# A change to a kernel

A Trainium2 kernel in Tile. Each change is traced through the code before it is run; then its result is given, and at the end why.

## The inputs

From the reference program:

~~~python
kernel_name = 'mk_cond_resid_d2_seqx_r2_c85c95'
~~~

The reference program's inputs, by name, type and shape:

~~~text
x: float32 [8, 512, 512]
cond_1024: float32 [8, 512]
L0_cond_base_layer: float32 [512, 512]
L0_cond_w1: float32 [512, 512]
L0_cond_b1: float32 [512]
L0_cond_w2: float32 [512, 8192]
L0_cond_b2: float32 [8192]
L0_cond_ln_g: float32 [512]
L0_cond_ln_b: float32 [512]
L1_cond_router_W: float32 [1024, 8]
L1_cond_router_bias: float32 [8]
L1_cond_w1: float32 [512, 1024]
L1_cond_w3: float32 [512, 1024]
L1_cond_w2: float32 [1024, 512]
L1_cond_W1e: float32 [8, 512, 512]
L1_cond_W2e: float32 [8, 512, 512]
~~~

## The kernel

This version passes the check below. Lines that stand in the diff are not repeated here, as marked.

~~~python
from contextlib import ExitStack
import concourse.bass as bass
import concourse.tile as tile
from concourse import mybir
from concourse.masks import make_identity
from concourse._compat import with_exitstack
F32 = mybir.dt.float32
F16 = mybir.dt.float16
I32 = mybir.dt.int32
U32 = mybir.dt.uint32
AF = mybir.ActivationFunctionType
ALU = mybir.AluOpType
AX = mybir.AxisListType
P = 128
D = 512
NB = 8
NT = 32
NE = 8
# ... lines 19 to 25 stand in the diff
SXA = 64.0
SH = 64.0
SW = 1024.0
SZ = 4.0
SG = 0.25
PASSES = ((0, 0), (0, 1), (1, 0))
@with_exitstack
def cond_resid_kernel(
    ctx: ExitStack,
    tc: tile.TileContext,
    x: bass.AP,
    cond: bass.AP,
    base_layer: bass.AP,
    c_w1: bass.AP,
    c_b1: bass.AP,
    c_w2: bass.AP,
    c_b2: bass.AP,
    ln_g: bass.AP,
    ln_b: bass.AP,
    router_W: bass.AP,
    router_bias: bass.AP,
    s_w1: bass.AP,
    s_w3: bass.AP,
    s_w2: bass.AP,
    W1e: bass.AP,
    W2e: bass.AP,
    out: bass.AP,
):
    nc = tc.nc
    PSUM = bass.MemoryType.PSUM
    xf = x.flatten_outer_dims()
    cst = ctx.enter_context(tc.tile_pool(name="cst", bufs=1, side="left"))
# ... lines 58 to 65 stand in the diff
    def split(hi, lo, src, scale):
        nc.scalar.activation(hi, src, AF.Copy, scale=scale)
        nc.vector.scalar_tensor_tensor(lo, src, scale, hi, op0=ALU.mult, op1=ALU.subtract)
    identF = cst.tile([P, P], F32, name="identF")
    make_identity(nc, identF)
    identH = cst.tile([P, P], F16, name="identH")
    nc.vector.tensor_copy(identH, identF)
    iotaF = cst.tile([P, P], F32, name="iotaF")
    iotaH = cst.tile([P, P], F16, name="iotaH")
    tokF = cst.tile([P, NT], F32, name="tokF")
    ones = cst.tile([P, P], F16, name="ones")
    nc.vector.memset(ones, 1.0)
    tri = cst.tile([P, P], F16, name="tri")
    nc.gpsimd.affine_select(
        out=tri, in_=ones, compare_op=ALU.is_gt, fill=0.0, base=0, pattern=[[1, P]], channel_multiplier=-1
    )
    bias8 = cst.tile([P, NE], F32, name="bias8")
    s_all = cst.tile([P, NT, NE], F32, name="s_all")
    idf = cst.tile([P, NT, 2], F32, name="idf")
    r16 = cst.tile([P, 4, 16], F16, name="r16")
    tb = cst.tile([P, NB, NE], F32, name="tb")
    sl = cst.tile([P, 2, NT], U32, name="sl")
# ... lines 88 to 105 stand in the diff
        nc.vector.tensor_copy(iotaF, iotaI)
        nc.vector.tensor_copy(iotaH, iotaI)
        tokI = p12.tile([P, NT], I32, tag="sz", bufs=2, name="tokI")
        nc.gpsimd.iota(tokI, pattern=[[P, NT]], base=-2048, channel_multiplier=1)
# ... lines 110 to 116 stand in the diff
        rwsb = p12.tile([P, 8, NE], F32, name="rwsb")
        b2sb = p12.tile([P, 2, 4, RANK], F32, name="b2sb")
        with nc.allow_non_contiguous_dma(reason="small vectors"):
# ... lines 120 to 126 stand in the diff
            for i in range(2):
                c = 2 * h + i
                nc.vector.scalar_tensor_tensor(
                    st[:, i, c * P : (c + 1) * P],
                    identF,
                    2.0,
                    st[:, i, c * P : (c + 1) * P],
                    op0=ALU.mult,
                    op1=ALU.add,
                )
# ... lines 137 to 163 stand in the diff
                    )
                    n += 1
        def base_block(b):
            for t in range(4):
                po = bank(("p1", "p3")[t % 2], 1, f"pb{b}_{t}")
                base_mm(po, b, t, True)
                nc.scalar.activation(y0_of(b, t), po, AF.Copy, scale=1.0 / (SX * SBASE))
        x_block(0)
        stats = p12.tile([NB, 6], F32, name="stats")
        nc.vector.bn_stats(stats, cond_sb)
        mv = p12.tile([NB, 2], F32, name="mv")
        nc.vector.bn_aggr(mv, stats)
        ve = p12.tile([NB, 1], F32, name="ve")
        nc.vector.tensor_scalar_add(ve, mv[:, 1:2], LN_EPS)
        rec = p12.tile([NB, 1], F32, name="rec")
        nc.vector.reciprocal(rec, ve)
        rs0 = p12.tile([NB, 1], F32, name="rs0")
        nc.scalar.activation(rs0, rec, AF.Sqrt)
        tn = p12.tile([NB, 1], F32, name="tn")
        nc.vector.tensor_mul(tn, rs0, rs0)
        nc.vector.tensor_mul(tn, tn, ve)
        nc.vector.tensor_scalar(tn, tn, -0.5, 1.5, op0=ALU.mult, op1=ALU.add)
        rs = p12.tile([NB, 1], F32, name="rs")
        nc.vector.tensor_mul(rs, rs0, tn)
        ae = p12.tile([NB, D], F32, tag="x2", bufs=2, name="ae")
        nc.vector.tensor_scalar(ae, cond_sb, mv[:, 0:1], rs, op0=ALU.subtract, op1=ALU.mult)
        nc.vector.tensor_mul(ae, ae, gb[:, 0, :])
        nc.vector.tensor_add(ae, ae, gb[:, 1, :])
        cT = p12.tile([P, 2, 4, NB], F32, name="cT")
        pct = bank("py", 4, "pct", (P, 2, 4, NB))
        for i, src in enumerate((ae, cond_sb)):
            for c in range(4):
                nc.tensor.transpose(pct[:, i, c, :], src[:, c * P : (c + 1) * P], identF[:NB, :NB])
# ... lines 197 to 203 stand in the diff
            for i in range(2):
                for c in range(4):
                    nc.tensor.matmul(
                        pht[:, 2 * h + i, :],
                        st[:, c, i * P : (i + 1) * P],
                        cT[:, 0, c, :],
                        start=(c == 0),
                        stop=(c == 3),
                    )
        hF = p12.tile([P, 4, NB], F32, name="hF")
        for j in range(4):
            nc.scalar.activation(hF[:, j, :], pht[:, j, :], AF.Gelu, bias=b1sb[:, j : j + 1])
        h16 = p12.tile([P, 4, 16], F16, name="h16")
        split(h16[:, :, 0:8], h16[:, :, 8:16], hF, SH)
        with nc.allow_non_contiguous_dma(reason="small vectors"):
            nc.sync.dma_start(rwsb, router_W.rearrange("(c p) e -> p c e", p=P))
            nc.sync.dma_start(b2sb, c_b2.rearrange("(a c p r) -> p a c r", a=2, p=P, r=RANK))
        nc.sync.dma_start(bias8, router_bias[None, :].to_broadcast([P, NE]))
        split(r16[:, :, 0:8], r16[:, :, 8:16], rwsb[:, 0:4, :], SW)
        ptl = bank("py", 4, "ptl", (NB, NE))
        for c in range(4):
            nc.tensor.matmul(
                ptl, cT[:, 1, c, :], rwsb[:, 4 + c, :], start=(c == 0), stop=(c == 3)
            )
        tl = p12.tile([NB, NE], F32, name="tl")
        nc.vector.tensor_copy(tl, ptl)
        tld = p12.tile([NB, NB, NE], F32, name="tld")
        nc.vector.tensor_tensor(
            tld,
            tl[:, None, :].to_broadcast([NB, NB, NE]),
            identF[:NB, :NB, None].to_broadcast([NB, NB, NE]),
            op=ALU.mult,
        )
        ones8 = p12.tile([NB, P], F32, name="ones8")
        nc.vector.memset(ones8, 1.0)
        ptb = bank("py", 4, "ptb", (P, NB, NE))
        nc.tensor.matmul(ptb, ones8, tld, start=True, stop=True)
        nc.vector.tensor_copy(tb, ptb)
# ... lines 242 to 257 stand in the diff
                    nc.tensor.matmul(
                        pxw[a][:, ch, r, :],
                        wh[:, hw, :].rearrange("p (d r) -> p r d", r=RANK)[:, r, :],
                        h16[:, kc, :],
                        start=(ch == 0 and kc == 0 and r == 0 and hw == 0),
                        stop=(ch == 3 and kc == 3 and r == RANK - 1 and hw == 1),
                        skip_group_check=True,
                    )
        def w2_end(a):
            xr = p12.tile([P, 4 * RANK, NB], F32, tag="x2", bufs=2, name=f"xr{a}")
            nc.vector.tensor_reduce(
                xr, pxw[a].rearrange("p c r (h b) -> p (c r) b h", h=2), AX.X, ALU.add
            )
            nc.vector.scalar_tensor_tensor(
                xab[a],
                xr,
                1.0 / (SH * SW),
                b2sb[:, a].rearrange("p c r -> p (c r)")[:, :, None].to_broadcast([P, 4 * RANK, NB]),
                op0=ALU.mult,
                op1=ALU.add,
            )
            v = xab[a].rearrange("p (c r) b -> p b c r", c=4)
            dst = (xap, xbp)[a]
            hi = dst[:, :, :, 0:8]
            nc.scalar.activation(hi, v, AF.Copy, scale=SXA)
            lo = dst[:, :, :, 8:16] if a == 0 else dst[:, :, :, 64:72]
            for c in range(4):
                nc.vector.scalar_tensor_tensor(
                    lo[:, :, c], v[:, :, c], SXA, hi[:, :, c], op0=ALU.mult, op1=ALU.subtract
                )
            if a == 0:
                for g in (32, 64):
                    nc.vector.tensor_copy(dst[:, :, :, g : g + 16], dst[:, :, :, 0:16])
            else:
                for g in (8, 32, 40):
                    nc.vector.tensor_copy(dst[:, :, :, g : g + 8], hi)
                nc.vector.tensor_copy(dst[:, :, :, 72:80], lo)
                for b in range(NB):
                    pt = bank("tr", 2, f"xbtp{b}", (96, 4, P), F16)
                    for c in range(4):
# ... lines 298 to 305 stand in the diff
                    if n == 15:
                        w2_end(0)
                    if n == 31:
# ... lines 309 to 320 stand in the diff
            k = SZ / (SX * SXA)
            nc.scalar.activation(sz, pz, AF.Copy, scale=k)
            nc.vector.scalar_tensor_tensor(
                sz[32:64, :], pz[32:64, :], k, sz[32:64, :], op0=ALU.mult, op1=ALU.subtract
            )
# ... lines 326 to 332 stand in the diff
                    base_mm(po, b, t, False)
# ... lines 334 to 367 stand in the diff
                lg,
                1.0 / SW,
                tb[:, b : b + 1, :].to_broadcast([P, 4, NE]),
# ... lines 371 to 390 stand in the diff
                split(dst[:, 0, c, :], dst[:, 1, c, :], st, SW)
            else:
                f = 2 * (n - 8)
                sv = st.rearrange("p (f o) -> p f o", f=2)
                nc.sync.dma_start(
# ... lines 396 to 410 stand in the diff
        return p3.tile(list(shape), dtype, tag=tag, bufs=bufs, name=name)
    def dispatch():
        A = wtile("hT", 3, "dA", (P, 2, 256))
        B = wtile("hT", 3, "dB", (P, 2, 256))
# ... lines 415 to 420 stand in the diff
            nc.vector.tensor_tensor(
                te(C[:, k, :]),
                iotaF[:, None, 0:NE].to_broadcast([P, NT, NE]),
                idf[:, :, k : k + 1].to_broadcast([P, NT, NE]),
                op=ALU.is_equal,
            )
        nc.vector.tensor_add(C[:, 2, :], C[:, 0, :], C[:, 1, :])
        pd = bank("tr", 2, "pd", (P, 2, 256))
        nc.tensor.matmul(pd[:, 0, :], tri, C[:, 2, :], start=True, stop=True)
        nc.tensor.matmul(pd[:, 1, :], ones, C[:, 2, :], start=True, stop=True)
        nc.vector.tensor_copy(et(cn), te(pd[:, 1, :]).rearrange("p t e -> p e t"))
        nc.vector.tensor_tensor_scan(sc, cn, cn, 0.0, op0=ALU.add, op1=ALU.max)
        d8 = cst.tile([P, 6, NE], F32, name="d8")
        send, ne, nt, tinc, adj = (d8[:, i, :] for i in range(5))
        nc.vector.tensor_copy(send, et(sc)[:, :, NT - 1])
        nc.vector.tensor_copy(ne[:, 0:1], send[:, 0:1])
        nc.vector.tensor_tensor(ne[:, 1:], send[:, 1:], send[:, : NE - 1], op=ALU.subtract)
        n8 = cst.tile([P, NE], I32, name="n8")
        nc.vector.tensor_scalar_add(n8, ne, 127.0)
        nc.vector.tensor_single_scalar(n8, n8, 7, op=ALU.logical_shift_right)
        nc.vector.tensor_copy(nt, n8)
        nc.vector.tensor_tensor_scan(tinc, nt, nt, 0.0, op0=ALU.add, op1=ALU.max)
        nc.vector.tensor_tensor(adj, tinc, nt, op=ALU.subtract)
        nc.vector.scalar_tensor_tensor(adj, adj, 128.0, ne, op0=ALU.mult, op1=ALU.add)
        nc.vector.tensor_tensor(adj, adj, send, op=ALU.subtract)
        nc.vector.tensor_tensor(sc, sc, cn, op=ALU.subtract)
        nc.vector.tensor_tensor(
            et(sc), et(sc), adj[:, :, None].to_broadcast([P, NE, NT]), op=ALU.add
        )
# ... lines 450 to 456 stand in the diff
        for k in range(2):
            nc.vector.tensor_tensor(tmp, slm, C[:, k, :], op=ALU.mult)
            nc.vector.tensor_reduce(slf[:, k, :], te(tmp), AX.X, ALU.add)
        nc.vector.tensor_copy(sl, slf)
        nc.vector.tensor_single_scalar(qr[:, 0], sl, 7, op=ALU.logical_shift_right)
        nc.vector.tensor_single_scalar(qr[:, 1], sl, 127, op=ALU.bitwise_and)
        nc.vector.tensor_copy(qrf, qr)
        cmp = (
            B[0:1].rearrange("p a b -> p (a b)").bitcast(F16)[:, : NSLOT * NE]
        ).rearrange("p (j e) -> p j e", e=NE)
        nc.vector.tensor_tensor(
            cmp,
            iotaF[0:1, 0:NSLOT, None].to_broadcast([1, NSLOT, NE]),
            tinc[0:1, None, :].to_broadcast([1, NSLOT, NE]),
            op=ALU.is_ge,
        )
        ef = C[0:1, 3, :].bitcast(F32)[:, :NSLOT]
        nc.vector.tensor_reduce(ef, cmp, AX.X, ALU.add)
        nc.vector.tensor_scalar_min(eidx, ef, float(NE - 1))
# ... lines 476 to 484 stand in the diff
                    qrf[:, 0, k, t : t + 1],
                    tokF[:, t : t + 1],
                    op0=ALU.is_equal,
                    op1=ALU.mult,
                )
                nc.tensor.matmul(
                    pa, rt, qt, start=(t == 0 and k == 0), stop=(t == NT - 1 and k == 1)
                )
        nc.vector.tensor_scalar_add(ids, pa, 2048.0)
        for k in range(2):
            nc.vector.tensor_tensor(
                tmp, s_all.rearrange("p t e -> p (t e)"), C[:, k, :], op=ALU.mult
            )
            nc.vector.tensor_reduce(sk[:, k, :], te(tmp), AX.X, ALU.add)
        nc.vector.tensor_add(den[:, 0], sk[:, 0], sk[:, 1])
        nc.vector.tensor_scalar_add(den[:, 1], den[:, 0], 1e-9)
        nc.vector.reciprocal(den[:, 2], den[:, 1])
        nc.vector.tensor_single_scalar(den[:, 1], den[:, 0], 1e-9, op=ALU.is_gt)
        nc.vector.tensor_scalar(den[:, 3], den[:, 1], -0.5, 0.5, op0=ALU.mult, op1=ALU.add)
        nc.vector.tensor_mul(den[:, 2], den[:, 2], den[:, 1])
        for k in range(2):
# ... lines 506 to 625 stand in the diff
                    start=(n == 0),
# ... lines 627 to 677 stand in the diff
    "L0_cond_base_layer",
    "L0_cond_w1",
    "L0_cond_b1",
    "L0_cond_w2",
    "L0_cond_b2",
    "L0_cond_ln_g",
    "L0_cond_ln_b",
    "L1_cond_router_W",
    "L1_cond_router_bias",
    "L1_cond_w1",
    "L1_cond_w3",
    "L1_cond_w2",
    "L1_cond_W1e",
    "L1_cond_W2e",
]
_OUTS = [((NT * P, D), "float32")]
def kernel(**inputs):
    import numpy as _np
    import concourse.bacc as _bacc
    import concourse.tile as _tile
    from concourse import mybir as _mybir
    from concourse.bass_utils import run_bass_kernel_spmd as _run
    nc = _bacc.Bacc("TRN2", target_bir_lowering=False, num_devices=1)
    arrays, args = {}, []
    for name in _INS:
        a = _np.ascontiguousarray(inputs[name])
        arrays[f"in_{name}_dram"] = a
        args.append(
            nc.dram_tensor(
                f"in_{name}_dram", a.shape, _mybir.dt.from_np(a.dtype), kind="ExternalInput"
            ).ap()
        )
    for i, (shape, dtype) in enumerate(_OUTS):
        dt = _mybir.dt.from_np(_np.dtype(dtype))
        args.append(nc.dram_tensor(f"out_{i}_dram", shape, dt, kind="ExternalOutput").ap())
    with _tile.TileContext(nc) as tc:
        cond_resid_kernel(tc, *args)
    r = _run(nc, [arrays], core_ids=[0])
    return r.results[0]["out_0_dram"].reshape(NB, NT * P // NB, D)
~~~

## The check

Each version is built for the chip and then run in the instruction-level simulator with its race detector on. The run must end, and the outputs must be finite and agree with the reference within bounds. A version can fail by a data race, a semaphore race, a deadlock, NaN or inf, wrong values, a read of memory that it has not written, or a refusal by the build. The simulator fills memory that was never written with NaN and refuses most reads of bytes that still belong to an earlier tile. Tile gives a tile its slot at its first write; tiles of one tag take their slots in the order in which the code first writes them, while other ready work may be reordered; a deadlock over slots is found when the kernel is built.

## Change 1, to the kernel above

~~~diff
--- before.py
+++ after.py
@@ -19,7 +19,8 @@
 HS = 1024
 RANK = 8
 NSLOT = 71
-NPRE = 6
+PRE = (0, 5, 3, 4, 1)
+POST = (2, 6, 7)
 LN_EPS = 1e-5
 SX = 16.0
 SBASE = 16.0
@@ -58,8 +59,8 @@
     big = ctx.enter_context(tc.tile_pool(name="big", bufs=1, side="left"))
     dram = ctx.enter_context(tc.tile_pool(name="dram", bufs=1, space=bass.MemoryType.DRAM))
     ps = ctx.enter_context(tc.tile_pool(name="ps", bufs=1, space=PSUM))
-    x2d = dram.tile([NT * P, D], F32, name="x2d")
-    bd = dram.tile([NPRE * 4 * P, D], F32, name="bd")
+    x2d = dram.tile([NT * P, 2 * D], F16, name="x2d")
+    bd = dram.tile([NB * 4 * P, D], F32, name="bd")
     yd = dram.tile([NSLOT * P, D], F32, name="yd")
     def bank(tag, bufs, name, shape=(P, 512), dtype=F32):
         return ps.tile(list(shape), dtype, tag=tag, bufs=bufs, name=name)
@@ -88,18 +89,79 @@
     gate = cst.tile([P, 2, NT], F32, name="gate")
     ids = cst.tile([P, NSLOT], U32, name="ids")
     eidx = cst.tile([1, NSLOT], I32, name="eidx")
-    xt = big.tile([P, NB, 2, 4, D], F16, name="xt")
+    xt = big.tile([P, NB, 4, 2, 4, P], F16, name="xt")
     ws1 = big.tile([P, 2, 4, HS], F16, name="ws1")
     ws3 = big.tile([P, 2, 4, HS], F16, name="ws3")
     ws2 = big.tile([P, 2, 8, D], F16, name="ws2")
+    wk = ctx.enter_context(tc.tile_pool(name="wk", bufs=1, side="left", reuse_waits="tile"))
+    w2e = xt.rearrange("p e t h c m -> p e (t h c m)").rearrange("p e (h c o) -> p e h c o", h=2, c=4)
+    w2st = ws1.rearrange("p a c n -> p (a c n)").bitcast(F32).rearrange("p (n w) -> p n w", n=4)
+    w2hl = ws3.rearrange("p a c n -> p (a c n)").rearrange("p (n h w) -> p n h w", n=4, h=2)
+    ws2v = ws2.rearrange("p a f o -> p (a f o)")
+    xbp = ws2v[:, 0 : NB * 4 * 96].rearrange("p (b c m) -> p b c m", b=NB, c=4)
+    y0a = ws2v[:, 4096:8192].bitcast(F32).rearrange("p (t o) -> p t o", t=4)
+    def transposed(dst, src):
+        nc.sync.dma_start_transpose(dst, src)
+    def stile(tag, bufs, name, shape=(P, D), dtype=F32):
+        return wk.tile(list(shape), dtype, tag=tag, bufs=bufs, name=name)
+    def shared_block(b, xsrc, finish, slot):
+        py = [bank("py", 4, f"py{b}_{t}") for t in range(4)]
+        def second(f, a):
+            for t in range(4):
+                for i, (ha, hw) in enumerate(PASSES):
+                    nc.tensor.matmul(
+                        py[t],
+                        a[:, ha, t * P : (t + 1) * P],
+                        ws2[:, hw, f, :],
+                        start=(f == 0 and i == 0),
+                        stop=(f == 7 and i == 2),
+                    )
+        prev = None
+        for f in range(8):
+            p1 = bank("p1", 1, f"p1_{b}_{f}")
+            p3_ = bank("p3", 1, f"p3_{b}_{f}")
+            for pp, w in ((p1, ws1), (p3_, ws3)):
+                n = 0
+                for c in range(4):
+                    for hw, hx in PASSES:
+                        nc.tensor.matmul(
+                            pp,
+                            w[:, hw, c, f * P : (f + 1) * P],
+                            xsrc[:, :, hx, c, :],
+                            start=(n == 0),
+                            stop=(n == 11),
+                        )
+                        n += 1
+            s = stile("s", 2, f"s{b}_{f}")
+            nc.scalar.activation(s, p1, AF.Silu, scale=1.0 / SW)
+            nc.vector.tensor_tensor(s, p3_, s, op=ALU.mult)
+            a = stile("aT", 2, f"a{b}_{f}", (P, 2, D), F16)
+            split(a[:, 0, :], a[:, 1, :], s, SG / SW)
+            if prev is not None:
+                second(*prev)
+            prev = (f, a)
+            slot()
+        second(*prev)
+        for t in range(4):
+            finish(b, t, py[t])
+    KS = 1.0 / (SG * SW * 3.0)
+    def finish_pre(b, t, py):
+        r0 = b * 512 + t * P
+        xh = stile("fxh", 2, f"fxh{b}_{t}", (P, 2, D), F16)
+        nc.sync.dma_start(xh.rearrange("p h c -> p (h c)"), x2d[r0 : r0 + P, :])
+        acc = stile("facc", 1, f"facc{b}_{t}")
+        nc.vector.scalar_tensor_tensor(acc, py, KS, xh[:, 0, :], op0=ALU.mult, op1=ALU.add)
+        nc.vector.tensor_tensor(acc, acc, xh[:, 1, :], op=ALU.add)
+        nc.sync.dma_start(bd[r0 : r0 + P, :], acc)
     with ExitStack() as c12:
         p12 = c12.enter_context(tc.tile_pool(name="p12", bufs=1, side="right", reuse_waits="tile"))
-        y0r = p12.tile([P, 3, 4, D], F32, name="y0r")
+        y0r = p12.tile([P, 2, 4, D], F32, name="y0r")
         def y0_of(b, t):
+            if b == 0:
+                return y0a[:, t, :]
             if b < 3:
-                return y0r[:, b, t, :]
-            slot = {3: 6, 4: 7}[b]
-            v = xt[:, slot].rearrange("p a b c -> p (a b c)").bitcast(F32)
+                return y0r[:, b - 1, t, :]
+            v = xt[:, b + 3].rearrange("p t h c m -> p (t h c m)").bitcast(F32)
             return v[:, t * D : (t + 1) * D]
         iotaI = p12.tile([P, P], I32, tag="sz", bufs=2, name="iotaI")
         nc.gpsimd.iota(iotaI, pattern=[[1, P]], base=0, channel_multiplier=0)
@@ -110,7 +172,7 @@
         nc.vector.tensor_copy(tokF, tokI)
         cond_sb = p12.tile([NB, D], F32, tag="x2", bufs=2, name="cond_sb")
         nc.sync.dma_start(cond_sb, cond)
-        gb = p12.tile([NB, 2, D], F32, tag="xs", bufs=2, name="gb")
+        gb = p12.tile([NB, 2, D], F32, tag="stg", bufs=3, name="gb")
         nc.sync.dma_start(gb[:, 0, :], ln_g[None, :].to_broadcast([NB, D]))
         nc.sync.dma_start(gb[:, 1, :], ln_b[None, :].to_broadcast([NB, D]))
         b1sb = p12.tile([P, 4], F32, name="b1sb")
@@ -120,7 +182,7 @@
             nc.sync.dma_start(b1sb, c_b1.rearrange("(c p) -> p c", p=P))
         bw = p12.tile([P, 2, 4, D], F16, name="bw")
         for h in range(2):
-            st = p12.tile([P, 2, D], F32, tag="stg", bufs=2, name=f"bst{h}")
+            st = p12.tile([P, 2, D], F32, tag="stg", bufs=3, name=f"bst{h}")
             nc.sync.dma_start(
                 st, base_layer[h * 256 : (h + 1) * 256, :].rearrange("(c p) o -> p c o", p=P)
             )
@@ -137,27 +199,22 @@
             split(bw[:, 0, 2 * h : 2 * h + 2, :], bw[:, 1, 2 * h : 2 * h + 2, :], st, SBASE)
         def x_block(b):
             for h in range(2):
-                xs = p12.tile([P, 2, D], F32, tag="xs", bufs=2, name=f"xs{b}_{h}")
+                xs = p12.tile([P, 2, D], F32, tag="stg", bufs=3, name=f"xs{b}_{h}")
                 r0 = b * 512 + h * 256
                 nc.sync.dma_start(xs, xf[r0 : r0 + 256, :].rearrange("(t p) c -> p t c", p=P))
-                for i in range(2):
-                    t = 2 * h + i
-                    pt = bank("tr", 2, f"xp{b}_{t}", (P, 4, P))
-                    for c in range(4):
-                        nc.tensor.transpose(pt[:, c, :], xs[:, i, c * P : (c + 1) * P], identF)
-                    split(
-                        xt[:, b, 0, :, t * P : (t + 1) * P],
-                        xt[:, b, 1, :, t * P : (t + 1) * P],
-                        pt,
-                        SX,
-                    )
+                xh = p12.tile([P, 2, 2, D], F16, tag="xh", bufs=2, name=f"xh{b}_{h}")
+                split(xh[:, :, 0, :], xh[:, :, 1, :], xs, SX)
+                transposed(
+                    xt[:, b, 2 * h : 2 * h + 2].rearrange("p t h c m -> p (t h c) m"),
+                    xh.rearrange("p t h c -> p (t h c)"),
+                )
         def base_mm(po, b, t, stop):
             n = 0
             for c in range(4):
                 for hx, hb in PASSES:
                     nc.tensor.matmul(
                         po,
-                        xt[:, b, hx, c, t * P : (t + 1) * P],
+                        xt[:, b, t, hx, c, :],
                         bw[:, hb, c, :],
                         start=(n == 0),
                         stop=(stop and n == 11),
@@ -197,7 +254,7 @@
         nc.vector.tensor_copy(cT, pct)
         pht = bank("py", 4, "pht", (P, 4, NB))
         for h in range(2):
-            st = p12.tile([P, 4, 256], F32, tag="stg", bufs=2, name=f"w1st{h}")
+            st = p12.tile([P, 4, 256], F32, tag="stg", bufs=3, name=f"w1st{h}")
             nc.sync.dma_start(
                 st, c_w1[:, h * 256 : (h + 1) * 256].rearrange("(c p) j -> p c j", p=P)
             )
@@ -242,16 +299,14 @@
         pxw = [bank("py", 4, f"pxw{a}", (P, 4, RANK, 16)) for a in range(2)]
         xab = [p12.tile([P, 4 * RANK, NB], F32, tag="sz", bufs=2, name=f"xab{a}") for a in range(2)]
         xap = p12.tile([P, NB, 4, 96], F16, name="xap")
-        xbp = p12.tile([P, NB, 4, 96], F16, name="xbp")
         nc.gpsimd.memset(xap.rearrange("p b c m -> p (b c m)").bitcast(F32), 0.0)
         nc.gpsimd.memset(xbp.rearrange("p b c m -> p (b c m)").bitcast(F32), 0.0)
         xbt = p12.tile([96, NB, D], F16, name="xbt")
         def w2_piece(n):
             a, ch, kc = n // 16, (n // 4) % 4, n % 4
-            st = p12.tile([P, 1024], F32, tag="stg", bufs=2, name=f"w2st{n}")
+            st, wh = w2st[:, n % 4, :], w2hl[:, n % 4]
             c0 = a * 4096 + ch * 1024
             nc.sync.dma_start(st, c_w2[kc * P : (kc + 1) * P, c0 : c0 + 1024])
-            wh = p12.tile([P, 2, 1024], F16, tag="w2h", bufs=2, name=f"w2h{n}")
             split(wh[:, 0, :], wh[:, 1, :], st, SW)
             for r in range(RANK):
                 for hw in range(2):
@@ -298,8 +353,7 @@
                         nc.tensor.transpose(pt[:, c, :], xbp[:, b, c, :], identH)
                     nc.vector.tensor_copy(xbt[:, b, :], pt.rearrange("p c o -> p (c o)"))
         for b in range(5):
-            if b:
-                x_block(b)
+            x_block(b + 1)
             for n in range(8 * b - 1 if b else 0, 8 * b + 7):
                 if n < 32:
                     w2_piece(n)
@@ -309,12 +363,12 @@
                         w2_end(1)
             base_block(b)
         def lowrank_z(b):
-            pz = bank("py", 4, f"pz{b}", (96, 512))
+            pz = bank("tr", 2, f"pz{b}", (96, 512))
             n = 0
             for c in range(4):
                 for hx in range(2):
                     nc.tensor.matmul(
-                        pz, xap[:, b, c, :], xt[:, b, hx, c, :], start=(n == 0), stop=(n == 7)
+                        pz, xap[:, b, c, :], xt[:, b, :, hx, c, :], start=(n == 0), stop=(n == 7)
                     )
                     n += 1
             sz = p12.tile([96, 512], F16, tag="sz", bufs=2, name=f"sz{b}")
@@ -326,7 +380,7 @@
             return sz
         def l0_block(b, fused):
             sz = lowrank_z(b)
-            prt = bank("py", 4, f"prt{b}", (P, 4, 16))
+            prt = bank("tr", 2, f"prt{b}", (P, 4, 16))
             for t in range(4):
                 po = bank(("p1", "p3")[t % 2], 1, f"pl{b}_{t}")
                 if fused:
@@ -334,34 +388,29 @@
                 nc.tensor.matmul(
                     po, sz[:, t * P : (t + 1) * P], xbt[:, b, :], start=not fused, stop=True
                 )
-                x2 = p12.tile([P, D], F32, tag="x2", bufs=2, name=f"x2_{b}_{t}")
+                xh = p12.tile([P, 2, D], F16, tag="x2h", bufs=3, name=f"x2h{b}_{t}")
                 if fused:
-                    nc.scalar.activation(x2, po, AF.Copy, scale=1.0 / (SX * SBASE))
+                    split(xh[:, 0, :], xh[:, 1, :], po, 1.0 / (SX * SBASE))
                 else:
+                    x2 = p12.tile([P, D], F32, tag="x2", bufs=2, name=f"x2_{b}_{t}")
                     nc.vector.scalar_tensor_tensor(
                         x2, po, 1.0 / (SZ * SXA), y0_of(b, t), op0=ALU.mult, op1=ALU.add
                     )
+                    split(xh[:, 0, :], xh[:, 1, :], x2, 1.0)
                 r0 = b * 512 + t * P
-                nc.sync.dma_start(x2d[r0 : r0 + P, :], x2)
-                pt = bank("tr", 2, f"x2p{b}_{t}", (P, 4, P))
-                for c in range(4):
-                    nc.tensor.transpose(pt[:, c, :], x2[:, c * P : (c + 1) * P], identF)
-                split(
-                    xt[:, b, 0, :, t * P : (t + 1) * P],
-                    xt[:, b, 1, :, t * P : (t + 1) * P],
-                    pt,
-                    1.0,
-                )
+                xh = xh.rearrange("p h c -> p (h c)")
+                transposed(xt[:, b, t].rearrange("p h c m -> p (h c) m"), xh)
+                nc.sync.dma_start(x2d[r0 : r0 + P, :], xh)
                 for c in range(4):
                     for hx in range(2):
                         nc.tensor.matmul(
                             prt[:, t, :],
-                            xt[:, b, hx, c, t * P : (t + 1) * P],
+                            xt[:, b, t, hx, c, :],
                             r16[:, c, :],
                             start=(c == 0 and hx == 0),
                             stop=(c == 3 and hx == 1),
                         )
-            lg = p12.tile([P, 4, NE], F32, tag="lg", bufs=2, name=f"lg{b}")
+            lg = s_all[:, 4 * b : 4 * b + 4, :]
             nc.vector.tensor_reduce(lg, prt.rearrange("p t (h e) -> p t e h", h=2), AX.X, ALU.add)
             nc.vector.scalar_tensor_tensor(
                 lg,
@@ -371,20 +420,8 @@
                 op0=ALU.mult,
                 op1=ALU.add,
             )
-            sb = s_all[:, 4 * b : 4 * b + 4, :]
-            nc.scalar.activation(sb, lg, AF.Sigmoid)
-            sel = p12.tile([P, 4, NE], F32, tag="sel", bufs=2, name=f"sel{b}")
-            nc.vector.tensor_tensor(
-                sel, sb, bias8[:, None, :].to_broadcast([P, 4, NE]), op=ALU.add
-            )
-            for t in range(4):
-                mx = p12.tile([P, 8], F32, tag="mx", bufs=2, name=f"mx{b}_{t}")
-                nc.vector.max(mx, sel[:, t, :])
-                ix = p12.tile([P, 8], U32, tag="ix", bufs=2, name=f"ix{b}_{t}")
-                nc.vector.max_index(ix, mx, sel[:, t, :])
-                nc.vector.tensor_copy(idf[:, 4 * b + t, :], ix[:, 0:2])
         def load_shared(n):
-            st = p12.tile([P, 1024], F32, tag="stg", bufs=2, name=f"wst{n}")
+            st = p12.tile([P, 1024], F32, tag="stg", bufs=3, name=f"wst{n}")
             if n < 8:
                 w, dst, c = (s_w1, ws1, n) if n < 4 else (s_w3, ws3, n - 4)
                 nc.sync.dma_start(st, w[c * P : (c + 1) * P, :])
@@ -396,15 +433,20 @@
                     sv, s_w2[f * P : (f + 2) * P, :].rearrange("(f p) o -> p f o", p=P)
                 )
                 split(ws2[:, 0, f : f + 2, :], ws2[:, 1, f : f + 2, :], sv, SW)
-        for i, (b, fused) in enumerate(
-            ((0, 0), (5, 1), (3, 0), (4, 0), (6, 1), (1, 0), (7, 1), (2, 0))
-        ):
-            if fused:
+        for i, (b, fused) in enumerate(((0, 0), (5, 1), (3, 0), (4, 0), (6, 1), (7, 1))):
+            if b > 5:
                 x_block(b)
             l0_block(b, fused)
-            for n in range(2 * i, 2 * i + 2):
+            for n in range(3 * i, 3 * i + 3):
                 if n < 12:
                     load_shared(n)
+        later = [(1, 0), (2, 0)]
+        def slot0():
+            if slot0.n in (0, 3):
+                l0_block(*later.pop(0))
+            slot0.n += 1
+        slot0.n = 0
+        shared_block(PRE[0], xt[:, PRE[0]], finish_pre, slot0)
     p3 = ctx.enter_context(tc.tile_pool(name="p3", bufs=1, side="right", reuse_waits="tile"))
     w1t = p3.tile([P, NE, 2, 4, D], F16, name="w1t")
     def wtile(tag, bufs, name, shape=(P, D), dtype=F32):
@@ -415,6 +457,17 @@
         C = wtile("hT", 3, "dC", (P, 4, 256), F16)
         cn, sc = A[:, 0, :], A[:, 1, :]
         slm, tmp = B[:, 0, :], B[:, 1, :]
+        nc.scalar.activation(s_all, s_all, AF.Sigmoid)
+        sel = A[:, 0, :].rearrange("p (t e) -> p t e", e=NE)
+        nc.vector.tensor_tensor(
+            sel, s_all, bias8[:, None, :].to_broadcast([P, NT, NE]), op=ALU.add
+        )
+        mx = A[:, 1, :].rearrange("p (t e) -> p t e", e=NE)
+        ix = B[:, 0, :].rearrange("p (t e) -> p t e", e=NE).bitcast(U32)
+        for t in range(NT):
+            nc.vector.max(mx[:, t, :], sel[:, t, :])
+            nc.vector.max_index(ix[:, t, :], mx[:, t, :], sel[:, t, :])
+        nc.vector.tensor_copy(idf, ix[:, :, 0:2])
         te = lambda a: a.rearrange("p (t e) -> p t e", e=NE)
         et = lambda a: a.rearrange("p (e t) -> p e t", t=NT)
         for k in range(2):
@@ -450,7 +503,8 @@
         nc.vector.tensor_tensor(
             te(slm), te(pd[:, 0, :]), et(sc).rearrange("p e t -> p t e"), op=ALU.add
         )
-        E = wtile("hT", 3, "dE", (P, 8, 2, NT))
+        E = wtile("hh", 2, "dE", (P, 8, 2, NT))
+        RQ = wtile("hh", 2, "dRQ", (P, 4, 256), F16)
         slf, sk = E[:, 0], E[:, 1]
         qrf, den = E[:, 2:4], E[:, 4:6].rearrange("p a b t -> p (a b) t")
         qr = E[:, 6:8].bitcast(U32)
@@ -476,9 +530,9 @@
         pa = bank("tr", 2, "pa", (P, NSLOT))
         for t in range(NT):
             for k in range(2):
-                rt = cst.tile([P, P], F16, tag="rt", bufs=2, name=f"rt{t}_{k}")
+                rq = RQ[:, (2 * t + k) % 4]
+                rt, qt = rq[:, 0:P], rq[:, P : P + NSLOT]
                 nc.vector.tensor_scalar(rt, iotaH, qrf[:, 1, k, t : t + 1], None, op0=ALU.is_equal)
-                qt = cst.tile([P, NSLOT], F16, tag="qt", bufs=2, name=f"qt{t}_{k}")
                 nc.vector.tensor_scalar(
                     qt,
                     iotaH[:, 0:NSLOT],
@@ -506,120 +560,38 @@
             nc.vector.tensor_mul(gate[:, k, :], sk[:, k, :], den[:, 2])
             nc.vector.tensor_add(gate[:, k, :], gate[:, k, :], den[:, 3])
         nc.vector.tensor_scalar_mul(gate, gate, 1.0 / 3.0)
-    def shared_block(b, xsrc, finish, slot):
-        py = [bank("py", 4, f"py{b}_{t}") for t in range(4)]
-        def second(f, a):
-            for t in range(4):
-                for i, (ha, hw) in enumerate(PASSES):
-                    nc.tensor.matmul(
-                        py[t],
-                        a[:, ha, t * P : (t + 1) * P],
-                        ws2[:, hw, f, :],
-                        start=(f == 0 and i == 0),
-                        stop=(f == 7 and i == 2),
-                    )
-        prev = None
-        for f in range(8):
-            p1 = bank("p1", 1, f"p1_{b}_{f}")
-            p3_ = bank("p3", 1, f"p3_{b}_{f}")
-            for pp, w in ((p1, ws1), (p3_, ws3)):
-                n = 0
-                for c in range(4):
-                    for hw, hx in PASSES:
-                        nc.tensor.matmul(
-                            pp,
-                            w[:, hw, c, f * P : (f + 1) * P],
-                            xsrc[:, hx, c, :],
-                            start=(n == 0),
-                            stop=(n == 11),
-                        )
-                        n += 1
-            s = wtile("s", 2, f"s{b}_{f}")
-            nc.scalar.activation(s, p1, AF.Silu, scale=1.0 / SW)
-            nc.vector.tensor_tensor(s, p3_, s, op=ALU.mult)
-            a = wtile("aT", 2, f"a{b}_{f}", (P, 2, D), F16)
-            split(a[:, 0, :], a[:, 1, :], s, SG / SW)
-            if prev is not None:
-                second(*prev)
-            prev = (f, a)
-            slot()
-        second(*prev)
-        for t in range(4):
-            finish(b, t, py[t])
-    KS = 1.0 / (SG * SW * 3.0)
-    def finish_pre(b, t, py):
-        r0 = b * 512 + t * P
-        x2 = wtile("x2", 2, f"fx{b}_{t}")
-        nc.sync.dma_start(x2, x2d[r0 : r0 + P, :])
-        nc.vector.scalar_tensor_tensor(x2, py, KS, x2, op0=ALU.mult, op1=ALU.add)
-        nc.sync.dma_start(bd[r0 : r0 + P, :], x2)
-    def gather_y(n):
-        ys = []
-        for k in range(2):
-            y = wtile("stg", 3, f"yg{n}_{k}")
-            nc.gpsimd.indirect_dma_start(
-                out=y,
-                out_offset=None,
-                in_=yd,
-                in_offset=bass.IndirectOffsetOnAxis(ap=sl[:, k, n : n + 1], axis=0),
-            )
-            ys.append(y)
-        return ys
-    def combine(n, acc, ys):
-        for k in range(2):
-            nc.vector.scalar_tensor_tensor(
-                acc, ys[k], gate[:, k, n : n + 1], acc, op0=ALU.mult, op1=ALU.add
-            )
-        nc.sync.dma_start(out[n * P : (n + 1) * P, :], acc)
-    def combine_pre(n):
-        acc = wtile("hT", 3, f"acc{n}")
-        nc.sync.dma_start(acc, bd[n * P : (n + 1) * P, :])
-        combine(n, acc, gather_y(n))
-    def finish_post(b, t, py):
-        n = b * 4 + t
-        x2 = wtile("x2", 2, f"fx{b}_{t}")
-        nc.sync.dma_start(x2, x2d[n * P : (n + 1) * P, :])
-        nc.vector.scalar_tensor_tensor(x2, py, KS, x2, op0=ALU.mult, op1=ALU.add)
-        combine(n, x2, gather_y(n))
     def load_expert(src, dst, e, c):
-        st = wtile("stg", 3, f"est{e}_{c}")
+        st = wtile("hT", 3, f"est{e}_{c}")
         nc.sync.dma_start(st, src[e, c * P : (c + 1) * P, :])
         split(dst[:, e, 0, c, :], dst[:, e, 1, c, :], st, SW)
     dispatch()
     loads = [(W1e, w1t, e, c) for e in range(NE) for c in range(4)]
-    loads += [(W2e, xt, e, c) for e in (6, 7) for c in range(4)]
-    for b in range(NPRE):
-        state = {"n": 0}
+    loads += [(W2e, w2e, e, c) for e in POST + PRE[:1] for c in range(4)]
+    for b in PRE[1:]:
         def slot():
-            state["n"] += 1
-            for _ in range(2 if b else 1):
+            for _ in range(2):
                 if loads:
                     load_expert(*loads.pop(0))
         shared_block(b, xt[:, b], finish_pre, slot)
-        loads += [(W2e, xt, b, c) for c in range(4)]
+        loads += [(W2e, w2e, b, c) for c in range(4)]
     while loads:
         load_expert(*loads.pop(0))
     def ex_gather(j):
-        xg = wtile("stg", 3, f"xg{j}")
+        xg = stile("fxh", 2, f"xg{j}", (P, 2 * D), F16)
         nc.gpsimd.indirect_dma_start(
             out=xg,
             out_offset=None,
             in_=x2d,
             in_offset=bass.IndirectOffsetOnAxis(ap=ids[:, j : j + 1], axis=0),
         )
-        return xg
-    def transpose_split(src, tag, bufs, name):
-        pt = bank("tr", 2, name + "p", (P, 4, P))
-        for c in range(4):
-            nc.tensor.transpose(pt[:, c, :], src[:, c * P : (c + 1) * P], identF)
-        dst = wtile(tag, bufs, name, (P, 2, 4, P), F16)
-        split(dst[:, 0], dst[:, 1], pt, 1.0)
-        return dst
+        xT = stile("aT", 2, f"xgt{j}", (P, 2, 4, P), F16)
+        transposed(xT.rearrange("p h c m -> p (h c) m"), xg)
+        return xT
     def ex_mm(po, lhs, w, ev):
         n = 0
         for c in range(4):
             for hx, hw in PASSES:
-                nc.tensor.matmul(
+                last = nc.tensor.matmul(
                     po,
                     lhs[:, hx, c, :],
                     w[:, bass.ds(ev, 1), hw, c, :].rearrange("p a o -> p (a o)"),
@@ -627,51 +599,95 @@
                     stop=(n == 11),
                 )
                 n += 1
-    xgs, xts, gs, evs = {}, {}, {}, {}
-    for j in range(3):
-        xgs[j] = ex_gather(j)
-    xts[0] = transpose_split(xgs.pop(0), "aT", 2, "xgt0")
-    for j in range(NSLOT + 1):
-        if j + 3 < NSLOT:
-            xgs[j + 3] = ex_gather(j + 3)
-        hT = None
-        if j:
-            hT = transpose_split(gs.pop(j - 1), "hT", 3, f"ht{j - 1}")
+        return last
+    def expert_of(j, after):
+        with tc.issue_after(after.ins) if after is not None else ExitStack():
+            return nc.tensor.value_load(eidx[0:1, j : j + 1], min_val=0, max_val=NE - 1)
+    LAG = 2
+    after = None
+    xts, hts, evs = {0: ex_gather(0)}, {}, {}
+    for j in range(NSLOT + LAG):
         if j + 1 < NSLOT:
-            xts[j + 1] = transpose_split(xgs.pop(j + 1), "aT", 2, f"xgt{j + 1}")
+            xts[j + 1] = ex_gather(j + 1)
         if j < NSLOT:
-            evs[j] = nc.tensor.value_load(eidx[0:1, j : j + 1], min_val=0, max_val=NE - 1)
+            evs[j] = expert_of(j, after)
             ph = bank(("p1", "p3")[j % 2], 1, f"ph{j}")
-            ex_mm(ph, xts.pop(j), w1t, evs[j])
-            g = wtile("s", 2, f"g{j}")
+            after = ex_mm(ph, xts.pop(j), w1t, evs[j])
+            g = stile("s", 2, f"g{j}")
             nc.scalar.activation(g, ph, AF.Gelu, scale=1.0 / SW)
-            gs[j] = g
-        if j:
-            po = bank("py", 4, f"pe{j - 1}")
-            ex_mm(po, hT, xt, evs.pop(j - 1))
-            y = wtile("x2", 2, f"y{j - 1}")
+            hh = wtile("hh", 2, f"hh{j}", (P, 2, D), F16)
+            split(hh[:, 0, :], hh[:, 1, :], g, 1.0)
+            hts[j] = wtile("hT", 3, f"ht{j}", (P, 2, 4, P), F16)
+            transposed(
+                hts[j].rearrange("p h c m -> p (h c) m"), hh.rearrange("p h c -> p (h c)")
+            )
+        if j >= LAG:
+            i = j - LAG
+            po = bank("py", 4, f"pe{i}")
+            ex_mm(po, hts.pop(i), w2e, evs.pop(i))
+            y = stile("s", 2, f"y{i}")
             nc.scalar.activation(y, po, AF.Copy, scale=1.0 / SW)
-            nc.sync.dma_start(yd[(j - 1) * P : j * P, :], y)
-    pre = list(range(NPRE * 4))
-    for b in range(NPRE, NB):
-        xsrc = w1t[:, b - NPRE]
+            nc.sync.dma_start(yd[i * P : (i + 1) * P, :], y)
+    xp = w1t.rearrange("p e h c o -> p e (h c o)")
+    np_ = len(POST)
+    rows = xp[:, np_:].rearrange("p e n -> p (e n)").bitcast(F32).rearrange(
+        "p (n o) -> p n o", o=D
+    )
+    nrow = [0]
+    def row():
+        nrow[0] += 1
+        return rows[:, (nrow[0] - 1) % (4 * (NE - np_)), :]
+    def summed(n):
+        acc, ys = row(), []
+        for k in range(2):
+            y = row()
+            nc.gpsimd.indirect_dma_start(
+                out=y,
+                out_offset=None,
+                in_=yd,
+                in_offset=bass.IndirectOffsetOnAxis(ap=sl[:, k, n : n + 1], axis=0),
+            )
+            ys.append(y)
+        if n // 4 in POST:
+            xh = row().bitcast(F16)
+            nc.sync.dma_start(xh, x2d[n * P : (n + 1) * P, :])
+            nc.gpsimd.tensor_tensor(acc, xh[:, 0:D], xh[:, D : 2 * D], op=ALU.add)
+        else:
+            nc.sync.dma_start(acc, bd[n * P : (n + 1) * P, :])
+        for k in range(2):
+            nc.vector.scalar_tensor_tensor(
+                acc, ys[k], gate[:, k, n : n + 1], acc, op0=ALU.mult, op1=ALU.add
+            )
+        return acc
+    def result(n, acc):
+        nc.sync.dma_start(out[n * P : (n + 1) * P, :], acc)
+    def finish_post(b, t, py):
+        acc = accs.pop(t)
+        nc.vector.scalar_tensor_tensor(acc, py, KS, acc, op0=ALU.mult, op1=ALU.add)
+        result(b * 4 + t, acc)
+    for i, b in enumerate(POST):
         for t in range(4):
             r0 = b * 512 + t * P
-            xr = wtile("stg", 3, f"xr{b}_{t}")
-            nc.sync.dma_start(xr, x2d[r0 : r0 + P, :])
-            pt = bank("tr", 2, f"xrp{b}_{t}", (P, 4, P))
-            for c in range(4):
-                nc.tensor.transpose(pt[:, c, :], xr[:, c * P : (c + 1) * P], identF)
-            split(
-                xsrc[:, 0, :, t * P : (t + 1) * P], xsrc[:, 1, :, t * P : (t + 1) * P], pt, 1.0
-            )
+            transposed(
+                xp[:, i, t * 1024 : (t + 1) * 1024].rearrange("p (i m) -> p i m", m=P),
+                x2d[r0 : r0 + P, :],
+            )
+    pre = [4 * b + t for b in PRE for t in range(4)]
+    for i, b in enumerate(POST):
+        xsrc = xp[:, i].rearrange("p (t h c m) -> p t h c m", t=4, h=2, c=4)
+        state, accs = [0], {}
         def slot():
-            for _ in range(2):
-                if pre:
-                    combine_pre(pre.pop(0))
+            state[0] += 1
+            if state[0] >= 5:
+                t = state[0] - 5
+                accs[t] = summed(4 * b + t)
+            elif i or state[0] > 1:
+                for _ in range(2):
+                    if pre:
+                        n = pre.pop(0)
+                        result(n, summed(n))
         shared_block(b, xsrc, finish_post, slot)
-    while pre:
-        combine_pre(pre.pop(0))
+    assert not pre
 _INS = [
     "x",
     "cond_1024",
~~~

### Trace

1. Diff inventory, in order.
- Constants: `PRE=(0,5,3,4,1)`, `POST=(2,6,7)` replace `NPRE`.
- DRAM: `x2d` becomes f16 [4096,1024]; `bd` covers 8 blocks.
- `xt` becomes [P,8,4,2,4,128]; new pool `wk`; views `w2e`, `w2st` (ws1), `w2hl` (ws3), `xbp` and `y0a` (ws2).
- `shared_block` and `finish_pre` move up, onto tags s, aT, fxh, facc.
- `gb` and `xs` join `stg` (3 buffers); `x_block` and `l0_block` use DMA transposes; `pz` and `prt` move to `tr`.
- `lg` lives in `s_all`; sigmoid and top-2 move into `dispatch`; E and RQ move to `hh`.
- Block 0's shared pass runs inside p12, with l0 of blocks 1 and 2 in its slots.
- Expert loop gets LAG 2 and `issue_after`; the final phase uses a row ring in `w1t`.

2. View sizes. `ws1` holds 2·4·1024 = 8192 f16 = 4096 f32, so four `w2st` rows of 1024 fit. `w2hl` is 4·2·1024 = 8192 f16. `xbp` takes 8·4·96 = 3072 f16 from 0; `y0a` takes 4096..8191, which is 2048 f32 = 4·512. They are disjoint. `w2e` regroups 4·2·4·128 = 4096 as 2·4·512. All exact.

3. Does any reused buffer lose live data? `load_shared` first writes ws1 at i=0, after every `w2_piece`. It writes ws2 from n=8, at i=2; `y0_of(0,·)` is read by `l0_block(0)` at i=0, and `xbp` was last read in `w2_end(1)` at n=31. y0 of 3 and 4 sits in xt[6] and xt[7]; the order 0,5,3,4,6,7 puts `x_block(6)` and `x_block(7)` after `l0_block(4)`. y0 of 1 and 2 is `y0r[:, b - 1]`, and y0r stays until p12 ends. The program order keeps each value, and Tile tracks these as accesses of the same tiles.

4. Transpose layout. `xh` flattens (t h c): column t·1024+h·512+c·128+p. A blocked transpose puts it at dst[p,(t h c),m], which is what `xt[:, b, t, hx, c, :]` reads: contraction channel on partitions, token m free. The l0 version has 8 blocks (h c), and x2d rows are the same (h c), so the POST reload from DRAM matches `"p (t h c m)"`. The Trainium skill's DMA page asks for a 2-byte dtype, an SBUF destination, a partition count that is a multiple of 16, and an SP or ACT issuer; f16, 128 rows and `nc.sync` satisfy that. The same page warns of corruption between two transposing streams. Every call goes through `transposed`, hence SP only; the GpSimd gathers carry no transpose. The builder's acceptance of a 3-D destination is not shown.

5. Moving operands. `xsrc[:, :, hx, c, :]` is [P,4,128], 512 columns into one 512-column bank; dim 0 alone steps partitions and t, m are element steps. Legal for hardware; column order t·128+m agrees with `a[:, ha, t * P : ...]`. Whether the builder insists on equal rank is not visible.

6. PSUM slots. py 4 + tr 2 + p1 + p3 = 8 banks. In `l0_block`, tr sees pz then prt; the next pz needs the old pz, released by sz. In `shared_block(0)`, p1_0_0 and p3_0_0 are consumed by s before `slot()` writes pl1_0 to pl1_3, which alternate the same banks and are each read by x2. pxw and ptb are finished before py0_0. No cycle arises.

7. SBUF slots. Can `gb` in stg block its own release? Its readers compute ae from `cond_sb` and stats, none of which need a later stg tile; bst and xs wait at most for them. aT: a2 needs a0, and `second(0)` is issued at f=1. hT in experts: at j, ht_{j-2}, ht_{j-1} and ht_j are three tiles; ht_{j-3} was read in iteration j-1. xgt: two live. In dispatch A, B, C fill hT, E and RQ fill hh, and est waits for dispatch, which needs no est. No deadlock is found.

8. Space, in bytes. cst with 32-byte rounding is 5184; big is 65536+3·16384 = 114688; wk is 3·4096+2048 = 14336; left total 134208. p3 is 65536+6144+4096 = 75776: sum 209984 against about 208 KiB. p12: 16384+12288+8192+4096+2048+8192+6144+8192+6144, plus about 2080 of small tiles, is 73760: sum 207968. Both fit.

9. Dispatch. `s_all` is filled by all eight l0 blocks: six in the loop, 1 and 2 at slot0 counts 0 and 3. Sigmoid runs in place before `sel`, and the gates read sigmoid values as before. sel and mx occupy A's halves and are dead before cn and sc are written; ix occupies B[:,0], copied to idf before slm is written. RQ row: rt 0..127, qt 128..198 of 256, ring of 4, with the tile's own read-write tracking.

10. Weights. W2e loads: 2, 6, 7, 0, then 5, 3, 4, 1, each after its shared pass; xt[2], xt[6], xt[7] are overwritten, but POST is reloaded from x2d. xt[0] was used in p12. All eight experts are covered. 48+16 loads, with the final `while` draining.

11. Residual values. `finish_pre` adds hi and lo to py·KS, so x2 keeps about 22 bits. The fused split reads po from PSUM and hi from SBUF, a single PSUM input. The GpSimd add takes only SBUF rows, f16 in and f32 out.

12. Row ring: could an acc be overwritten before `finish_post`? Rows are xp[:,3:], 5·4096 f16 = 20 rows of 512 f32. States 5 to 8 call `summed` four times, 4 rows each: 16 rows, so the first acc survives. Pre entries: i=0 gives 3·2 = 6, i=1 gives 8, i=2 takes the last 6 of 20; `assert not pre` holds. POST rows use xp[:,0..2], disjoint; writing w1t waits for the dynamic expert reads of it.

13. Expert indices. Two loads may stay outstanding; evs j-2..j make three live values. `issue_after` ties each load behind the preceding ph matmul on the same engine, an edge that cannot invert data order. i runs 0..70, so every yd row is written before the gathers.

14. Weighing. No fault follows from the printed lines. The riskiest new access is the ring of rows holding accs until `finish_post`, closed by 4·4 = 16 ≤ `4 * (NE - np_)` = 20. Remaining doubt lies in builder checks on the transpose and operand shapes. The forecast is a pass.

Verdict before the run: it passes the check (chance of passing: 79 in 100).

### Result

The version passed the check.

## Why change 1 passed

A near version deadlocked:

~~~text
DeadlockException: Deadlock detected!
Tile fxh0_2_2473 (needed by I-2474, InstDMACopy from kernel.py::151) is waiting for a slot of tag 'fxh' of pool 'wk' (bufs=2); all of that tag's slots are held by fxh0_0_2461, fxh0_1_2467.
Tile pz2_2190 (needed by I-2191, InstMatmult from kernel.py::370) is waiting for a slot of tag 'py' of pool 'ps' (bufs=4); all of that tag's slots are held by py0_0_1939, py0_1_1940, py0_2_1941, py0_3_1942.
If the tiles on a line above must be live at the same time, raise bufs= for their tag or give some of them another tag.
  line 724, in kernel: with _tile.TileContext(nc) as tc:
~~~

From that version to this one:

~~~diff
--- before.py
+++ after.py
@@ -364,5 +364,5 @@
             base_block(b)
         def lowrank_z(b):
-            pz = bank("py", 4, f"pz{b}", (96, 512))
+            pz = bank("tr", 2, f"pz{b}", (96, 512))
             n = 0
             for c in range(4):
@@ -381,5 +381,5 @@
         def l0_block(b, fused):
             sz = lowrank_z(b)
-            prt = bank("py", 4, f"prt{b}", (P, 4, 16))
+            prt = bank("tr", 2, f"prt{b}", (P, 4, 16))
             for t in range(4):
                 po = bank(("p1", "p3")[t % 2], 1, f"pl{b}_{t}")
@@ -592,5 +592,5 @@
         for c in range(4):
             for hx, hw in PASSES:
-                nc.tensor.matmul(
+                last = nc.tensor.matmul(
                     po,
                     lhs[:, hx, c, :],
@@ -600,5 +600,10 @@
                 )
                 n += 1
+        return last
+    def expert_of(j, after):
+        with tc.issue_after(after.ins) if after is not None else ExitStack():
+            return nc.tensor.value_load(eidx[0:1, j : j + 1], min_val=0, max_val=NE - 1)
     LAG = 2
+    after = None
     xts, hts, evs = {0: ex_gather(0)}, {}, {}
     for j in range(NSLOT + LAG):
@@ -606,7 +611,7 @@
             xts[j + 1] = ex_gather(j + 1)
         if j < NSLOT:
-            evs[j] = nc.tensor.value_load(eidx[0:1, j : j + 1], min_val=0, max_val=NE - 1)
+            evs[j] = expert_of(j, after)
             ph = bank(("p1", "p3")[j % 2], 1, f"ph{j}")
-            ex_mm(ph, xts.pop(j), w1t, evs[j])
+            after = ex_mm(ph, xts.pop(j), w1t, evs[j])
             g = stile("s", 2, f"g{j}")
             nc.scalar.activation(g, ph, AF.Gelu, scale=1.0 / SW)
~~~

The place most likely to break is `shared_block(PRE[0], xt[:, PRE[0]], finish_pre, slot0)`, which runs `l0_block` for blocks 1 and 2 between its own matmuls. At f=1 `second(*prev)` first writes `py0_0` to `py0_3`, filling all four `py` slots until `finish` runs after f=7. The second `l0_block` comes at `slot0.n` 3, inside that span.

The line that keeps it right is `pz = bank("tr", 2, f"pz{b}", (96, 512))`, with `prt` on the same tag. There `pz2` needs only the slot of `pz1`, which the evacuation into `sz` frees.

The near version had both on `py`. Its message names `pz2_2190` waiting with `py0_0` to `py0_3` as holders. The cycle likely closes through the single-slot tags: `pl2_0` is written into `p1` before `p1_0_4`, so the remaining f trips wait for `sz` of block 2, and `py0_*` cannot finish. The rule, from the message and the build's slot order: a tile gets no slot while all of its tag's slots are held, and tiles of one tag are first written in code order. The `fxh0_2` line is likely a consequence: `fxh0_0` and `fxh0_1` wait for `py` results. The `expert_of` edits of the same diff concern another loop and likely play no part.

On a chip. No chip run of this version is shown, and a pass in the simulator leaves that open.

The trace in hindsight. The forecast was right. Step 6 decided it: tag `tr` for `pz` and `prt`, with `sz` freeing the old `pz`. It followed only `pl1_0` to `pl1_3`, not block 2 at the fourth slot, and did not say that `py` is full by then; step 14 put the main risk in the row ring, which recounts to 16 of 20 rows. The byte sums recount to 209984 and 207968 of about 208 KiB, and the loads to 48+16. The pass settles for the builder and simulator the doubts of steps 4 and 5 on the 3-D transpose destination and operand rank. Step 13's claim on `issue_after` holds: the edge follows code order on one engine, and the build found no cycle.

To carry over. When a block of work is moved into the middle of a loop that holds every PSUM slot of a tag until its end, check that no tile of the moved work takes that tag, and follow single-slot tags shared by both for the wait that closes a cycle.
